# Constant set-up split between GpSimd and Vector, with separate readiness semaphores, in a fused embedding, pairwise-interaction and MLP kernel

A Trainium2 kernel in raw Bass, reviewed for correctness before it was run.

## The reference

~~~python
import numpy as np
import jax
import jax.numpy as jnp
def _softmax(x, axis=-1):
    return jax.nn.softmax(x, axis=axis)
def _gelu(x):
    return jax.nn.gelu(x, approximate=True)
def _silu(x):
    return jax.nn.silu(x)
def _sigmoid(x):
    return jax.nn.sigmoid(x)
def _layernorm(x, axis=-1, eps=1e-05):
    m = jnp.mean(x, axis=axis, keepdims=True)
    v = jnp.var(x, axis=axis, keepdims=True)
    return (x - m) / jnp.sqrt(v + eps)
def _scatter_add(tgt, idx, src, axis=0):
    return tgt.at[idx].add(src)
def _segment_sum(src, seg, n):
    return jax.ops.segment_sum(src, seg, n)
kernel_name = 'mk_dlrm_tower_d1_rec_r8_e1c05f'
def setup_inputs(seed: int=0):
    np.random.seed(seed)
    _w = jnp.asarray
    def _rec_inputs():
        import jax
        import jax.numpy as jnp
        _tk = jax.random.key(seed)
        dense_ctx = jax.random.normal(jax.random.fold_in(_tk, 190), (2048, 16), jnp.float32)
        ids = jnp.stack([jax.random.randint(jax.random.fold_in(_tk, 200 + f), (2048,), 0, v, jnp.int32) for f, v in enumerate([12500, 1000, 1250, 1000, 12500, 12500, 1250, 1250, 12500, 1250, 125000, 125000, 1000, 12500, 1250, 12500, 12500, 12500, 1000, 12500, 1250, 12500, 1250, 1000, 1000, 12500, 12500, 12500, 1000, 1250, 1000, 1250, 1000, 12500, 1250, 1000, 12500, 1250, 1250, 1250])], axis=1)
        tbl_0 = 0.05 * jax.random.normal(jax.random.fold_in(_tk, 500 + 0), (12500, 64), jnp.float32)
        tbl_1 = 0.05 * jax.random.normal(jax.random.fold_in(_tk, 500 + 1), (1000, 64), jnp.float32)
        tbl_2 = 0.05 * jax.random.normal(jax.random.fold_in(_tk, 500 + 2), (1250, 64), jnp.float32)
        tbl_3 = 0.05 * jax.random.normal(jax.random.fold_in(_tk, 500 + 3), (1000, 64), jnp.float32)
        tbl_4 = 0.05 * jax.random.normal(jax.random.fold_in(_tk, 500 + 4), (12500, 64), jnp.float32)
        tbl_5 = 0.05 * jax.random.normal(jax.random.fold_in(_tk, 500 + 5), (12500, 64), jnp.float32)
        tbl_6 = 0.05 * jax.random.normal(jax.random.fold_in(_tk, 500 + 6), (1250, 64), jnp.float32)
        tbl_7 = 0.05 * jax.random.normal(jax.random.fold_in(_tk, 500 + 7), (1250, 64), jnp.float32)
        tbl_8 = 0.05 * jax.random.normal(jax.random.fold_in(_tk, 500 + 8), (12500, 64), jnp.float32)
        tbl_9 = 0.05 * jax.random.normal(jax.random.fold_in(_tk, 500 + 9), (1250, 64), jnp.float32)
        tbl_10 = 0.05 * jax.random.normal(jax.random.fold_in(_tk, 500 + 10), (125000, 64), jnp.float32)
        tbl_11 = 0.05 * jax.random.normal(jax.random.fold_in(_tk, 500 + 11), (125000, 64), jnp.float32)
        tbl_12 = 0.05 * jax.random.normal(jax.random.fold_in(_tk, 500 + 12), (1000, 64), jnp.float32)
        tbl_13 = 0.05 * jax.random.normal(jax.random.fold_in(_tk, 500 + 13), (12500, 64), jnp.float32)
        tbl_14 = 0.05 * jax.random.normal(jax.random.fold_in(_tk, 500 + 14), (1250, 64), jnp.float32)
        tbl_15 = 0.05 * jax.random.normal(jax.random.fold_in(_tk, 500 + 15), (12500, 64), jnp.float32)
        tbl_16 = 0.05 * jax.random.normal(jax.random.fold_in(_tk, 500 + 16), (12500, 64), jnp.float32)
        tbl_17 = 0.05 * jax.random.normal(jax.random.fold_in(_tk, 500 + 17), (12500, 64), jnp.float32)
        tbl_18 = 0.05 * jax.random.normal(jax.random.fold_in(_tk, 500 + 18), (1000, 64), jnp.float32)
        tbl_19 = 0.05 * jax.random.normal(jax.random.fold_in(_tk, 500 + 19), (12500, 64), jnp.float32)
        tbl_20 = 0.05 * jax.random.normal(jax.random.fold_in(_tk, 500 + 20), (1250, 64), jnp.float32)
        tbl_21 = 0.05 * jax.random.normal(jax.random.fold_in(_tk, 500 + 21), (12500, 64), jnp.float32)
        tbl_22 = 0.05 * jax.random.normal(jax.random.fold_in(_tk, 500 + 22), (1250, 64), jnp.float32)
        tbl_23 = 0.05 * jax.random.normal(jax.random.fold_in(_tk, 500 + 23), (1000, 64), jnp.float32)
        tbl_24 = 0.05 * jax.random.normal(jax.random.fold_in(_tk, 500 + 24), (1000, 64), jnp.float32)
        tbl_25 = 0.05 * jax.random.normal(jax.random.fold_in(_tk, 500 + 25), (12500, 64), jnp.float32)
        tbl_26 = 0.05 * jax.random.normal(jax.random.fold_in(_tk, 500 + 26), (12500, 64), jnp.float32)
        tbl_27 = 0.05 * jax.random.normal(jax.random.fold_in(_tk, 500 + 27), (12500, 64), jnp.float32)
        tbl_28 = 0.05 * jax.random.normal(jax.random.fold_in(_tk, 500 + 28), (1000, 64), jnp.float32)
        tbl_29 = 0.05 * jax.random.normal(jax.random.fold_in(_tk, 500 + 29), (1250, 64), jnp.float32)
        tbl_30 = 0.05 * jax.random.normal(jax.random.fold_in(_tk, 500 + 30), (1000, 64), jnp.float32)
        tbl_31 = 0.05 * jax.random.normal(jax.random.fold_in(_tk, 500 + 31), (1250, 64), jnp.float32)
        tbl_32 = 0.05 * jax.random.normal(jax.random.fold_in(_tk, 500 + 32), (1000, 64), jnp.float32)
        tbl_33 = 0.05 * jax.random.normal(jax.random.fold_in(_tk, 500 + 33), (12500, 64), jnp.float32)
        tbl_34 = 0.05 * jax.random.normal(jax.random.fold_in(_tk, 500 + 34), (1250, 64), jnp.float32)
        tbl_35 = 0.05 * jax.random.normal(jax.random.fold_in(_tk, 500 + 35), (1000, 64), jnp.float32)
        tbl_36 = 0.05 * jax.random.normal(jax.random.fold_in(_tk, 500 + 36), (12500, 64), jnp.float32)
        tbl_37 = 0.05 * jax.random.normal(jax.random.fold_in(_tk, 500 + 37), (1250, 64), jnp.float32)
        tbl_38 = 0.05 * jax.random.normal(jax.random.fold_in(_tk, 500 + 38), (1250, 64), jnp.float32)
        tbl_39 = 0.05 * jax.random.normal(jax.random.fold_in(_tk, 500 + 39), (1250, 64), jnp.float32)
        _rk = jax.random.fold_in(_tk, 7)
        W_top1 = 0.0354441 * jax.random.normal(jax.random.fold_in(_tk, 801), (796, 512), jnp.float32)
        W_top2 = 0.0441942 * jax.random.normal(jax.random.fold_in(_tk, 802), (512, 256), jnp.float32)
        W_top3 = 0.0625 * jax.random.normal(jax.random.fold_in(_tk, 803), (256, 1), jnp.float32)
        b_top1 = jnp.zeros((512,), jnp.float32)
        b_top2 = jnp.zeros((256,), jnp.float32)
        return (dense_ctx, ids, tbl_0, tbl_1, tbl_2, tbl_3, tbl_4, tbl_5, tbl_6, tbl_7, tbl_8, tbl_9, tbl_10, tbl_11, tbl_12, tbl_13, tbl_14, tbl_15, tbl_16, tbl_17, tbl_18, tbl_19, tbl_20, tbl_21, tbl_22, tbl_23, tbl_24, tbl_25, tbl_26, tbl_27, tbl_28, tbl_29, tbl_30, tbl_31, tbl_32, tbl_33, tbl_34, tbl_35, tbl_36, tbl_37, tbl_38, tbl_39, W_top1, b_top1, W_top2, b_top2, W_top3)
    dense_ctx, ids, tbl_0, tbl_1, tbl_2, tbl_3, tbl_4, tbl_5, tbl_6, tbl_7, tbl_8, tbl_9, tbl_10, tbl_11, tbl_12, tbl_13, tbl_14, tbl_15, tbl_16, tbl_17, tbl_18, tbl_19, tbl_20, tbl_21, tbl_22, tbl_23, tbl_24, tbl_25, tbl_26, tbl_27, tbl_28, tbl_29, tbl_30, tbl_31, tbl_32, tbl_33, tbl_34, tbl_35, tbl_36, tbl_37, tbl_38, tbl_39, W_top1, b_top1, W_top2, b_top2, W_top3 = _rec_inputs()
    def _L0_rec_setup():
        import jax, jax.numpy as jnp
        import numpy as np
        B, N, E = (1024, 40, 64)
        P = N * (N - 1) // 2
        def _pair_indices(n):
            row, col = ([], [])
            for i in range(n - 1):
                for j in range(i + 1, n):
                    row.append(i)
                    col.append(j)
            return (np.asarray(row), np.asarray(col))
        key = jax.random.key(seed)
        k1, k2 = jax.random.split(key)
        inputs = jax.random.normal(k1, (B, N, E), dtype=jnp.float32)
        std = float(np.sqrt(2.0 / (E + E)))
        param = jax.random.normal(k2, (E, P, E), dtype=jnp.float32) * std
        return {'inputs': inputs, 'param': param}
    _L0_rec_all = _L0_rec_setup()
    _L0_rec_in = {k: v for k, v in _L0_rec_all.items() if k in ('param',)}
    del _L0_rec_all
    return {'dense_ctx': dense_ctx, 'ids': ids, 'tbl_0': tbl_0, 'tbl_1': tbl_1, 'tbl_2': tbl_2, 'tbl_3': tbl_3, 'tbl_4': tbl_4, 'tbl_5': tbl_5, 'tbl_6': tbl_6, 'tbl_7': tbl_7, 'tbl_8': tbl_8, 'tbl_9': tbl_9, 'tbl_10': tbl_10, 'tbl_11': tbl_11, 'tbl_12': tbl_12, 'tbl_13': tbl_13, 'tbl_14': tbl_14, 'tbl_15': tbl_15, 'tbl_16': tbl_16, 'tbl_17': tbl_17, 'tbl_18': tbl_18, 'tbl_19': tbl_19, 'tbl_20': tbl_20, 'tbl_21': tbl_21, 'tbl_22': tbl_22, 'tbl_23': tbl_23, 'tbl_24': tbl_24, 'tbl_25': tbl_25, 'tbl_26': tbl_26, 'tbl_27': tbl_27, 'tbl_28': tbl_28, 'tbl_29': tbl_29, 'tbl_30': tbl_30, 'tbl_31': tbl_31, 'tbl_32': tbl_32, 'tbl_33': tbl_33, 'tbl_34': tbl_34, 'tbl_35': tbl_35, 'tbl_36': tbl_36, 'tbl_37': tbl_37, 'tbl_38': tbl_38, 'tbl_39': tbl_39, 'W_top1': W_top1, 'b_top1': b_top1, 'W_top2': W_top2, 'b_top2': b_top2, 'W_top3': W_top3, 'L0_rec_param': _L0_rec_in['param']}
def reference(dense_ctx, ids, tbl_0, tbl_1, tbl_2, tbl_3, tbl_4, tbl_5, tbl_6, tbl_7, tbl_8, tbl_9, tbl_10, tbl_11, tbl_12, tbl_13, tbl_14, tbl_15, tbl_16, tbl_17, tbl_18, tbl_19, tbl_20, tbl_21, tbl_22, tbl_23, tbl_24, tbl_25, tbl_26, tbl_27, tbl_28, tbl_29, tbl_30, tbl_31, tbl_32, tbl_33, tbl_34, tbl_35, tbl_36, tbl_37, tbl_38, tbl_39, W_top1, b_top1, W_top2, b_top2, W_top3, L0_rec_param):
    import jax
    import jax.numpy as jnp
    def _L0_rec_ref(inputs, param):
        import jax, jax.numpy as jnp
        import numpy as np
        B, N, E = (1024, 40, 64)
        P = N * (N - 1) // 2
        def _pair_indices(n):
            row, col = ([], [])
            for i in range(n - 1):
                for j in range(i + 1, n):
                    row.append(i)
                    col.append(j)
            return (np.asarray(row), np.asarray(col))
        n = inputs.shape[1]
        rowidx, colidx = _pair_indices(n)
        p = inputs[:, rowidx]
        q = inputs[:, colidx]
        out = jnp.einsum('bie,fie,bif->bi', p, param, q)
        return out[:, None, :]
    e = jnp.stack([tbl_0[ids[:, 0]], tbl_1[ids[:, 1]], tbl_2[ids[:, 2]], tbl_3[ids[:, 3]], tbl_4[ids[:, 4]], tbl_5[ids[:, 5]], tbl_6[ids[:, 6]], tbl_7[ids[:, 7]], tbl_8[ids[:, 8]], tbl_9[ids[:, 9]], tbl_10[ids[:, 10]], tbl_11[ids[:, 11]], tbl_12[ids[:, 12]], tbl_13[ids[:, 13]], tbl_14[ids[:, 14]], tbl_15[ids[:, 15]], tbl_16[ids[:, 16]], tbl_17[ids[:, 17]], tbl_18[ids[:, 18]], tbl_19[ids[:, 19]], tbl_20[ids[:, 20]], tbl_21[ids[:, 21]], tbl_22[ids[:, 22]], tbl_23[ids[:, 23]], tbl_24[ids[:, 24]], tbl_25[ids[:, 25]], tbl_26[ids[:, 26]], tbl_27[ids[:, 27]], tbl_28[ids[:, 28]], tbl_29[ids[:, 29]], tbl_30[ids[:, 30]], tbl_31[ids[:, 31]], tbl_32[ids[:, 32]], tbl_33[ids[:, 33]], tbl_34[ids[:, 34]], tbl_35[ids[:, 35]], tbl_36[ids[:, 36]], tbl_37[ids[:, 37]], tbl_38[ids[:, 38]], tbl_39[ids[:, 39]]], axis=1)
    z = _L0_rec_ref(e, L0_rec_param)
    z = z.reshape(z.shape[0], -1)
    h = jnp.concatenate([z, dense_ctx], axis=1)
    h = jnp.maximum(h @ W_top1 + b_top1, 0.0)
    h = jnp.maximum(h @ W_top2 + b_top2, 0.0)
    y = h @ W_top3
    return y
_drawn_inputs = setup_inputs
def setup_inputs(seed=0):
    import zlib
    import numpy as np
    out = dict(_drawn_inputs(seed))
    spreads = {'b_top1': (0.0, 0.1), 'b_top2': (0.0, 0.1)}
    factors = {}
    for name, (base, spread) in spreads.items():
        noise = np.random.default_rng([zlib.crc32(name.encode()), seed]).standard_normal(out[name].shape)
        drawn = base * np.exp(spread * noise) if base else spread * noise
        out[name] = jnp.asarray(drawn.astype(out[name].dtype))
    for name, factor in factors.items():
        out[name] = (out[name] * factor).astype(out[name].dtype)
    return out
~~~

## The kernel before

This version failed with a data race:

~~~text
RaceCondition: Serialization hazard (Pool instruction with Q7 core 4 writing SBUF partitions 64-79 then Pool instruction with Q7 core 0 writing SBUF partitions 64-79): the earlier instruction is Pool instruction #10 and engine Pool is only synchronized with Pool instructions through #8 when the current instruction issues; two Q7 cores both reading, or both writing, the same 16 SBUF partitions at the same time can corrupt data and hang the Pool engine (seen on trn2 hardware). Make the Pool engine wait for the earlier instruction's completion before it issues the current one.
Earlier instruction:
I-213 :  PL TensorScalarAffineSelect out=[dt.float32@ident_set:[[136, 128], [1, 136]]] in=[R[Pool_val_1065353216_214], dt.float32@ident_set:[[136, 128], [1, 136]]] base=8 pattern=[[-1, 136]] channel_multiplier=1 compare_op=AluOpType.not_equal fill_value=nan  update:S[consts_ready]++1
Current instruction:
I-217 :  PL Memset out=[dt.float32@ones_set+3999:[[62, 64], [1, 1]]] mode=Const constant=1065353216  update:S[consts_ready]++1
~~~

~~~python
import numpy as np
import concourse.bass as bass
import concourse.mybir as mybir
FIELDS, E, BATCH, DENSE = 40, 64, 2048, 16
H1, H2 = 512, 256
P = 128
B = 512
CHUNKS = BATCH // B
ROWT = B // P
KP = FIELDS // 2
TILES = [(k, i) for k in range(KP) for i in range(2 * k + 1)]
NT = len(TILES)
NP = NT // 2
WT = 4
NW = NT // WT
ZT = 64
NZ = -(-NT // ZT)
LAST_ROWS_FREE = 8
G_SLOTS, Q_SLOTS, W_SLOTS, T_SLOTS, R_SLOTS = 10, 4, 5, 2, 4
W_ON_VECTOR = (1, 3)
W_ON_POOL = tuple(s for s in range(W_SLOTS) if s not in W_ON_VECTOR)
RED_LAG = 2
def pair_index(i, j):
    return i * FIELDS - i * (i + 1) // 2 + j - i - 1
def z_row(t, half):
    block, u = divmod(t, ZT)
    return block * P + 32 * (u % 4) + 2 * (u // 4) + half
def prep_at(k):
    return max(0, (k * k - 12) // 2)
def build(nc, dense_t, ids, tables, w_tiles, w1, b1, w2, b2, w3, y):
    from contextlib import ExitStack
    f32, f32r, i32 = mybir.dt.float32, mybir.dt.float32r, mybir.dt.int32
    ALU, ACT = mybir.AluOpType, mybir.ActivationFunctionType
    with ExitStack() as ctx:
        def sb(name, shape, dt=f32):
            return ctx.enter_context(nc.sbuf_tensor(name, shape, dt))
        def sem(name):
            return ctx.enter_context(nc.semaphore(name))
        ids_all = sb("ids_all", [P, BATCH // P, FIELDS], i32)
        ids_early = sb("ids_early", [P, ROWT, FIELDS // 2], i32)
        ids_late = sb("ids_late", [P, ROWT, FIELDS // 2], i32)
        rows = sb("rows", [P, G_SLOTS, ROWT, 2 * E])
        ident = sb("ident", [P, 8 + P])
        ones = sb("ones", [P, 62])
        q = sb("q", [P, Q_SLOTS, B])
        p = sb("p", [P, FIELDS, B], f32r)
        w_raw = sb("w_raw", [P, W_SLOTS, WT * P])
        w_hi = sb("w_hi", [P, W_SLOTS, WT * P], f32r)
        w_lo = sb("w_lo", [P, W_SLOTS, WT * P], f32r)
        product = sb("product", [P, R_SLOTS, 2, B])
        z = sb("z", [P, NZ, B])
        dense_sb = sb("dense_sb", [DENSE, B])
        w1_sb = sb("w1_sb", [P, NZ, H1])
        w2_sb = sb("w2_sb", [P, H1 // P, H2])
        w3_sb = sb("w3_sb", [P, H2 // P])
        b1_sb = sb("b1_sb", [P, H1 // P])
        b2_sb = sb("b2_sb", [P, H2 // P])
        h1 = sb("h1", [P, H1 // P, B])
        h2 = sb("h2", [P, H2 // P, B])
        y_sb = sb("y_sb", [1, B])
        t_ps = ctx.enter_context(nc.psum_tensor("t_ps", [P, T_SLOTS, 2, B], f32))
        z_ps = ctx.enter_context(nc.psum_tensor("z_ps", [P, 2, B], f32))
        x_ps = ctx.enter_context(nc.psum_tensor("x_ps", [P, 2, B], f32))
        ids_in = sem("ids_in")
        layers_in = sem("layers_in")
        dense_in = sem("dense_in")
        y_out = sem("y_out")
        consts_ready = sem("consts_ready")
        ids_ready = sem("ids_ready")
        lookups_begun = sem("lookups_begun")
        raw_in = [sem(f"raw_in{s}") for s in range(W_SLOTS)]
        rows_in = [sem(f"rows_in{s}") for s in range(G_SLOTS)]
        x_ready = sem("x_ready")
        lo_vector = sem("lo_vector")
        lo_pool = sem("lo_pool")
        FREE_X, FREE_V, FREE_P = G_SLOTS, len(W_ON_VECTOR), len(W_ON_POOL)
        e_hi = sem("e_hi")
        e_ready = sem("e_ready")
        hi_ready = sem("hi_ready")
        t_ready = sem("t_ready")
        product_ready = sem("product_ready")
        summed = sem("summed")
        z_ready = sem("z_ready")
        layer_ps = sem("layer_ps")
        layer_sb = sem("layer_sb")
        PIECES = H1 // P + H2 // P + 1
        block = ctx.enter_context(nc.Block())
        def lo_of(g):
            turn, s = divmod(g, W_SLOTS)
            if s in W_ON_VECTOR:
                return lo_vector, len(W_ON_VECTOR) * KW, len(W_ON_VECTOR) * turn + W_ON_VECTOR.index(s), FREE_V
            return lo_pool, len(W_ON_POOL) * KW, len(W_ON_POOL) * turn + W_ON_POOL.index(s), FREE_P
        KW = NW // W_SLOTS
        @block.sync
        def _(sp):
            sp.dma_start(ids_all[:], ids.rearrange("(t p) f -> p t f", p=P)).then_inc(ids_in, 16)
            def load_granules(c, j):
                for s in range(W_SLOTS):
                    free, _, n, _ = lo_of(s)
                    per_turn = len(W_ON_VECTOR) if s in W_ON_VECTOR else len(W_ON_POOL)
                    sp.wait_ge(free, c * (per_turn * KW) + j * per_turn + (n + 1))
                    col = j * (W_SLOTS * WT * P) + s * WT * P
                    for half in range(2):
                        sp.dma_start(w_raw[64 * half:64 * half + 64, s, :], w_tiles[:, bass.ds(col, WT * P)])\
                          .then_inc(raw_in[s], 16)
            load_granules(0, 0)
            sp.dma_start(w1_sb[:], w1).then_inc(layers_in, 16)
            sp.dma_start(b1_sb[:], b1).then_inc(layers_in, 16)
            sp.dma_start(w2_sb[:], w2).then_inc(layers_in, 16)
            sp.dma_start(b2_sb[:], b2).then_inc(layers_in, 16)
            sp.dma_start(w3_sb[:], w3).then_inc(layers_in, 16)
            with sp.Fori(1, KW) as j:
                load_granules(0, j)
            with sp.Fori(1, CHUNKS) as c:
                with sp.Fori(0, KW) as j:
                    load_granules(c, j)
        @block.gpsimd
        def _(pool):
            def copy_ids(c, late, nth):
                dst = ids_late if late else ids_early
                src = ids_all[:, bass.ds(c * ROWT, ROWT), (FIELDS // 2) * late:(FIELDS // 2) * (late + 1)]
                nc.gpsimd.tensor_copy(dst[:], src).then_inc(ids_ready, 1)
                pool.wait_ge(ids_ready, nth)
                pool.sem_inc(lookups_begun, 1)
            def lookup(c, k, m):
                t, h = divmod(m, 2)
                if m == 0:
                    pool.wait_ge(x_ready, c * KP + (k + 1))
                    pool.sem_inc(lookups_begun, 1)
                late, col = divmod(2 * k + h, FIELDS // 2)
                idx = (ids_late if late else ids_early)[:, t, col:col + 1]
                nc.gpsimd.indirect_dma_start(
                    rows[:, k % G_SLOTS, t, h * E:(h + 1) * E], None, tables[2 * k + h],
                    bass.IndirectOffsetOnAxis(idx, axis=0)).then_inc(rows_in[k % G_SLOTS], 16)
            def low_weights(c, g):
                s = g % W_SLOTS
                pool.wait_ge(hi_ready, c * NW + (g + 1))
                nc.gpsimd.tensor_tensor(w_lo[:, s, :], w_raw[:, s, :], w_hi[:, s, :].bitcast(f32),
                                        ALU.subtract).then_inc(lo_pool, 1)
            def chunk(c, first, last):
                for n in range(NP):
                    if n == 0 and not first:
                        copy_ids(c, 1, c * 2 + 2)
                    if n == NP // 2 and not last:
                        copy_ids(c + 1, 0, c * 2 + 3)
                    for k in range(KP):
                        for m in range(2 * ROWT):
                            if k >= KP // 2 or first:
                                at = (k - KP // 2) * 10 + m if not first else min(max(0, (k * k - 12) // 2 - 12), 9 * k)
                                if at == n:
                                    lookup(c, k, m)
                            if k < KP // 2 and not last and NP // 2 + 10 * k + m == n:
                                lookup(c + 1, k, m)
                    for g in range(NW):
                        if g % W_SLOTS in W_ON_POOL and max(0, 2 * g - 5) == n:
                            low_weights(c, g)
            pool.wait_ge(ids_in, 16)
            copy_ids(0, 0, 1)
            copy_ids(0, 1, 2)
            pool.sem_inc(lo_pool, FREE_P)
            nc.gpsimd.memset(ident[:], 0.0).then_inc(consts_ready, 1)
            nc.gpsimd.memset(ones[:], 0.0).then_inc(consts_ready, 1)
            pool.wait_ge(consts_ready, 2)
            nc.gpsimd.affine_select(out=ident[:], in_=ident[:], compare_op=ALU.not_equal, fill=1.0, base=8,
                                    pattern=[[-1, 8 + P]], channel_multiplier=1).then_inc(consts_ready, 1)
            nc.gpsimd.memset(ones[0:64, 30:31], 1.0).then_inc(consts_ready, 1)
            nc.gpsimd.memset(ones[64:128, 31:32], 1.0).then_inc(consts_ready, 1)
            chunk(0, True, False)
            with pool.Fori(1, CHUNKS - 1) as c:
                chunk(c, False, False)
            chunk(CHUNKS - 1, False, True)
        @block.scalar
        def _(act):
            def high_parts(c, k):
                act.wait_ge(x_ready, c * KP + (FREE_X + k + 1))
                if k >= Q_SLOTS:
                    act.wait_ge(product_ready, c * NP + (k - Q_SLOTS + 1) ** 2 // 2 + 1)
                x = x_ps[:, k % 2, :]
                nc.scalar.copy(q[:, k % Q_SLOTS, :], x)
                nc.scalar.copy(p[0:64, 2 * k, :], x[0:64, :])
                nc.scalar.copy(p[64:128, 2 * k + 1, :], x[64:128, :]).then_inc(e_hi, 1)
            def high_weights(c, g):
                s = g % W_SLOTS
                if g >= W_SLOTS:
                    act.wait_ge(t_ready, c * NP + 2 * (g - W_SLOTS) + 2)
                act.wait_ge(raw_in[s], c * (32 * KW) + 32 * (g // W_SLOTS + 1))
                nc.scalar.copy(w_hi[:, s, :], w_raw[:, s, :]).then_inc(hi_ready, 1)
            def keep_z(c, block_):
                act.wait_ge(summed, c * NP + min((block_ + 1) * ZT // 2, NP))
                nc.scalar.copy(z[:, block_, :], z_ps[:, block_ % 2, :]).then_inc(z_ready, 1)
            with act.Fori(0, CHUNKS) as c:
                act.dma_start(dense_sb[:], dense_t[:, bass.ds(c * B, B)]).then_inc(dense_in, 16)
                for n in range(NP):
                    for k in range(KP):
                        if prep_at(k) == n:
                            high_parts(c, k)
                    for g in range(NW):
                        if max(0, 2 * g - 6) == n:
                            high_weights(c, g)
                    for blk in range(NZ - 1):
                        if (blk + 1) * ZT // 2 + RED_LAG + 1 == n:
                            keep_z(c, blk)
                keep_z(c, NZ - 1)
                act.wait_ge(layers_in, 80)
                for m in range(H1 // P):
                    act.wait_ge(layer_ps, c * PIECES + (m + 1))
                    nc.scalar.activation(h1[:, m, :], x_ps[:, m % 2, :], ACT.Relu, bias=b1_sb[:, m:m + 1])\
                      .then_inc(layer_sb, 1)
                for m in range(H2 // P):
                    act.wait_ge(layer_ps, c * PIECES + (H1 // P + m + 1))
                    nc.scalar.activation(h2[:, m, :], x_ps[:, m % 2, :], ACT.Relu, bias=b2_sb[:, m:m + 1])\
                      .then_inc(layer_sb, 1)
                act.wait_ge(layer_ps, c * PIECES + PIECES)
                act.wait_ge(y_out, c * 16)
                nc.scalar.copy(y_sb[:], x_ps[0:1, 0, :]).then_inc(layer_sb, 1)
                act.wait_ge(layer_sb, c * PIECES + PIECES)
                act.dma_start(y[:, bass.ds(c * B, B)], y_sb[:]).then_inc(y_out, 16)
            act.wait_ge(y_out, 16 * CHUNKS)
        @block.vector
        def _(dve):
            def low_parts(c, k):
                dve.wait_ge(e_hi, c * KP + (k + 1))
                x = x_ps[:, k % 2, :]
                nc.vector.tensor_tensor(p[64:128, 2 * k, :], x[0:64, :], p[0:64, 2 * k, :].bitcast(f32),
                                        ALU.subtract)
                nc.vector.tensor_tensor(p[0:64, 2 * k + 1, :], x[64:128, :],
                                        p[64:128, 2 * k + 1, :].bitcast(f32), ALU.subtract).then_inc(e_ready, 1)
            def low_weights(c, g):
                s = g % W_SLOTS
                dve.wait_ge(hi_ready, c * NW + (g + 1))
                nc.vector.tensor_tensor(w_lo[:, s, :], w_raw[:, s, :], w_hi[:, s, :].bitcast(f32),
                                        ALU.subtract).then_inc(lo_vector, 1)
            def products(c, n):
                k0, k1 = TILES[2 * n][0], TILES[2 * n + 1][0]
                if n >= R_SLOTS:
                    dve.wait_ge(summed, c * NP + (n - R_SLOTS + 1))
                dve.wait_ge(t_ready, c * NP + (n + 1))
                out, t = product[:, n % R_SLOTS, :, :], t_ps[:, n % T_SLOTS, :, :]
                if k0 == k1:
                    both = q[:, k0 % Q_SLOTS:k0 % Q_SLOTS + 1, :].to_broadcast([P, 2, B])
                    nc.vector.tensor_tensor(out, t, both, ALU.mult).then_inc(product_ready, 1)
                else:
                    nc.vector.tensor_tensor(out[:, 0, :], t[:, 0, :], q[:, k0 % Q_SLOTS, :], ALU.mult)
                    nc.vector.tensor_tensor(out[:, 1, :], t[:, 1, :], q[:, k1 % Q_SLOTS, :], ALU.mult)\
                      .then_inc(product_ready, 1)
            dve.sem_inc(lo_vector, FREE_V)
            with dve.Fori(0, CHUNKS) as c:
                for n in range(NP):
                    for k in range(KP):
                        if prep_at(k) == n:
                            low_parts(c, k)
                    for g in range(NW):
                        if g % W_SLOTS in W_ON_VECTOR and max(0, 2 * g - 5) == n:
                            low_weights(c, g)
                    products(c, n)
        @block.tensor
        def _(pe):
            def transpose_rows(c, k):
                if k >= 2:
                    pe.wait_ge(e_ready, c * KP + (k - 1))
                pe.wait_ge(rows_in[k % G_SLOTS],
                           c * (KP // G_SLOTS * 128) + 128 * (k // G_SLOTS + 1))
                for t in range(ROWT):
                    last = nc.tensor.transpose(x_ps[:, k % 2, t * P:(t + 1) * P],
                                               rows[:, k % G_SLOTS, t, :], ident[:, 8:8 + P])
                last.then_inc(x_ready, 1)
            def multiply(c, n):
                g = 2 * n // WT
                if 2 * n % WT == 0:
                    done, per_chunk, nth, start = lo_of(g)
                    pe.wait_ge(done, c * per_chunk + (start + nth + 1))
                if n >= T_SLOTS:
                    pe.wait_ge(product_ready, c * NP + (n - T_SLOTS + 1))
                for h in range(2):
                    k, i = TILES[2 * n + h]
                    if i == 0:
                        pe.wait_ge(e_ready, c * KP + (k + 1))
                    w = slice((2 * n + h) % WT * P, ((2 * n + h) % WT + 1) * P)
                    nc.tensor.matmul(t_ps[:, n % T_SLOTS, h, :], w_lo[:, g % W_SLOTS, w], p[:, i, :],
                                     start=True, stop=False)
                    last = nc.tensor.matmul(t_ps[:, n % T_SLOTS, h, :], w_hi[:, g % W_SLOTS, w], p[:, i, :],
                                            start=False, stop=True)
                last.then_inc(t_ready, 1)
            def sum_features(c, n):
                if 2 * n == (NZ - 1) * ZT:
                    pe.wait_ge(dense_in, c * 16 + 16)
                pe.wait_ge(product_ready, c * NP + (n + 1))
                for h in range(2):
                    blk, u = divmod(2 * n + h, ZT)
                    group, s = u % 4, u // 4
                    if u == 0 and blk >= 2:
                        pe.wait_ge(z_ready, c * NZ + (blk - 1))
                    last_of_group = min(ZT, NT - blk * ZT) // 4 - 1
                    last = nc.tensor.matmul(z_ps[32 * group:32 * group + 32, blk % 2, :],
                                            ones[:, 30 - 2 * s:62 - 2 * s], product[:, n % R_SLOTS, h, :],
                                            start=(s == 0), stop=(s == last_of_group))
                    if blk == NZ - 1 and u == 0:
                        nc.tensor.matmul(z_ps[0:32, blk % 2, :], ident[0:DENSE, 0:32], dense_sb[:, :],
                                         start=False, stop=False)
                last.then_inc(summed, 1)
            def layer(c, first_piece, pieces, weights, x, kt):
                for m in range(pieces):
                    piece = first_piece + m
                    if piece >= 2:
                        pe.wait_ge(layer_sb, c * PIECES + (piece - 1))
                    for j in range(kt):
                        last = nc.tensor.matmul(x_ps[:, piece % 2, :], weights[:, j, m * P:(m + 1) * P],
                                                x[:, j, :], start=(j == 0), stop=(j == kt - 1))
                    last.then_inc(layer_ps, 1)
            pe.sem_inc(x_ready, FREE_X)
            pe.wait_ge(consts_ready, 5)
            with pe.Fori(0, CHUNKS) as c:
                pe.wait_ge(layer_sb, c * PIECES)
                for n in range(NP):
                    for k in range(KP):
                        if prep_at(k) == n:
                            transpose_rows(c, k)
                    multiply(c, n)
                    if n >= RED_LAG:
                        sum_features(c, n - RED_LAG)
                for n in range(NP - RED_LAG, NP):
                    sum_features(c, n)
                pe.wait_ge(layers_in, 80)
                pe.wait_ge(z_ready, c * NZ + NZ)
                layer(c, 0, H1 // P, w1_sb, z, NZ)
                pe.wait_ge(layer_sb, c * PIECES + H1 // P)
                layer(c, H1 // P, H2 // P, w2_sb, h1, H1 // P)
                pe.wait_ge(layer_sb, c * PIECES + PIECES - 1)
                for j in range(H2 // P):
                    last = nc.tensor.matmul(x_ps[0:1, 0, :], w3_sb[:, j:j + 1], h2[:, j, :],
                                            start=(j == 0), stop=(j == H2 // P - 1))
                last.then_inc(layer_ps, 1)
def kernel(**inputs):
    import concourse.bacc as bacc
    from concourse.bass_utils import run_bass_kernel_spmd
    a = {n: np.asarray(v) for n, v in inputs.items()}
    param = a["L0_rec_param"]
    w_tiles = np.zeros((E, NT, 2, E), param.dtype)
    w1 = np.zeros((NZ * P, H1), a["W_top1"].dtype)
    for t, (k, i) in enumerate(TILES):
        for half in range(2):
            if i < 2 * k + half:
                w_tiles[:, t, half] = param[:, pair_index(i, 2 * k + half)]
                w1[z_row(t, half)] = a["W_top1"][pair_index(i, 2 * k + half)]
    at = (NZ - 1) * P + LAST_ROWS_FREE
    w1[at:at + DENSE] = a["W_top1"][FIELDS * (FIELDS - 1) // 2:]
    def by_partition(x):
        return np.ascontiguousarray(x.reshape(-1, P, x.shape[-1]).transpose(1, 0, 2))
    arrays = {
        "dense_t": np.ascontiguousarray(a["dense_ctx"].T),
        "ids": np.ascontiguousarray(a["ids"]),
        "w_tiles": w_tiles.reshape(E, NT * P),
        "w1": by_partition(w1),
        "b1": np.ascontiguousarray(a["b_top1"].reshape(-1, P).T),
        "w2": by_partition(a["W_top2"]),
        "b2": np.ascontiguousarray(a["b_top2"].reshape(-1, P).T),
        "w3": np.ascontiguousarray(a["W_top3"].reshape(-1, P).T),
    }
    for f in range(FIELDS):
        arrays[f"tbl_{f}"] = np.ascontiguousarray(a[f"tbl_{f}"])
    nc = bacc.Bacc("TRN2", target_bir_lowering=False, num_devices=1)
    d = {n: nc.dram_tensor(n, v.shape, mybir.dt.from_np(v.dtype), kind="ExternalInput").ap()
         for n, v in arrays.items()}
    y = nc.dram_tensor("y", (1, BATCH), mybir.dt.float32, kind="ExternalOutput").ap()
    build(nc, d["dense_t"], d["ids"], [d[f"tbl_{f}"] for f in range(FIELDS)], d["w_tiles"],
          d["w1"], d["b1"], d["w2"], d["b2"], d["w3"], y)
    r = run_bass_kernel_spmd(nc, [arrays], core_ids=[0])
    return r.results[0]["y"].reshape(BATCH, 1)
~~~

## The change

The kernel gathers 40 embeddings per sample, forms all 780 bilinear pair interactions with split-precision float32r matmuls, and runs a three-layer tower on the result. The change removes the partial-partition memsets from GpSimd: `ones` is now built on Vector behind `ones_ready`. GpSimd builds only `ident`, and waits for `ident_ready` after the memset and again after the `affine_select`. The tensor engine waits for both constants before its first chunk.

~~~diff
--- before.py
+++ after.py
@@ -64,9 +64,10 @@
         ids_in = sem("ids_in")
         layers_in = sem("layers_in")
         dense_in = sem("dense_in")
         y_out = sem("y_out")
-        consts_ready = sem("consts_ready")
+        ident_ready = sem("ident_ready")
+        ones_ready = sem("ones_ready")
         ids_ready = sem("ids_ready")
         lookups_begun = sem("lookups_begun")
         raw_in = [sem(f"raw_in{s}") for s in range(W_SLOTS)]
         rows_in = [sem(f"rows_in{s}") for s in range(G_SLOTS)]
@@ -157,15 +158,13 @@
             pool.wait_ge(ids_in, 16)
             copy_ids(0, 0, 1)
             copy_ids(0, 1, 2)
             pool.sem_inc(lo_pool, FREE_P)
-            nc.gpsimd.memset(ident[:], 0.0).then_inc(consts_ready, 1)
-            nc.gpsimd.memset(ones[:], 0.0).then_inc(consts_ready, 1)
-            pool.wait_ge(consts_ready, 2)
+            nc.gpsimd.memset(ident[:], 0.0).then_inc(ident_ready, 1)
+            pool.wait_ge(ident_ready, 1)
             nc.gpsimd.affine_select(out=ident[:], in_=ident[:], compare_op=ALU.not_equal, fill=1.0, base=8,
-                                    pattern=[[-1, 8 + P]], channel_multiplier=1).then_inc(consts_ready, 1)
-            nc.gpsimd.memset(ones[0:64, 30:31], 1.0).then_inc(consts_ready, 1)
-            nc.gpsimd.memset(ones[64:128, 31:32], 1.0).then_inc(consts_ready, 1)
+                                    pattern=[[-1, 8 + P]], channel_multiplier=1).then_inc(ident_ready, 1)
+            pool.wait_ge(ident_ready, 2)
             chunk(0, True, False)
             with pool.Fori(1, CHUNKS - 1) as c:
                 chunk(c, False, False)
             chunk(CHUNKS - 1, False, True)
@@ -243,8 +242,12 @@
                     nc.vector.tensor_tensor(out[:, 0, :], t[:, 0, :], q[:, k0 % Q_SLOTS, :], ALU.mult)
                     nc.vector.tensor_tensor(out[:, 1, :], t[:, 1, :], q[:, k1 % Q_SLOTS, :], ALU.mult)\
                       .then_inc(product_ready, 1)
             dve.sem_inc(lo_vector, FREE_V)
+            nc.vector.memset(ones[:], 0.0).then_inc(ones_ready, 1)
+            dve.wait_ge(ones_ready, 1)
+            nc.vector.memset(ones[0:64, 30:31], 1.0).then_inc(ones_ready, 1)
+            nc.vector.memset(ones[64:128, 31:32], 1.0).then_inc(ones_ready, 1)
             with dve.Fori(0, CHUNKS) as c:
                 for n in range(NP):
                     for k in range(KP):
                         if prep_at(k) == n:
@@ -307,9 +310,10 @@
                         last = nc.tensor.matmul(x_ps[:, piece % 2, :], weights[:, j, m * P:(m + 1) * P],
                                                 x[:, j, :], start=(j == 0), stop=(j == kt - 1))
                     last.then_inc(layer_ps, 1)
             pe.sem_inc(x_ready, FREE_X)
-            pe.wait_ge(consts_ready, 5)
+            pe.wait_ge(ident_ready, 2)
+            pe.wait_ge(ones_ready, 3)
             with pe.Fori(0, CHUNKS) as c:
                 pe.wait_ge(layer_sb, c * PIECES)
                 for n in range(NP):
                     for k in range(KP):
~~~

## The check

The check is the build for the chip, then a run in the instruction-level simulator with its race detector on. The run must end, and the outputs must be finite and agree with the reference within bounds. The ways it can end:

A. it passes
B. a data race: two accesses to the same memory (SBUF, PSUM or DRAM) that nothing orders, a PSUM bank conflict among them
C. a semaphore race: a wait that different increments can meet, or an increment or clear that is not ordered with a wait and can change what the wait sees
D. deadlock or hang: instructions wait on each other for ever, whether the build finds the cycle, the simulator stops, or the run times out
E. NaN or inf turns up in an output or on the way
F. wrong values: finite, but they differ from the reference by more than the check allows
G. a read of memory that was never written or still holds another tile's data, or an access out of bounds
H. the build refuses the kernel: no space, an operand or instruction that the hardware rules do not allow, or a check of the builder such as low-precision accumulation
I. the chip stops the program with an error

## The review, before the run

**Changed lines.** GpSimd raises `ident_ready` twice, and its memset, `affine_select` and every later compute instruction start at partition 0. The reported core 4 / core 0 overlap is therefore gone. Vector raises `ones_ready` once, waits for 1, then raises it twice more on disjoint halves. PE waits for 2 and 3, exactly the totals. `ident[p, 8+p]` is 1, so `ident[:, 8:8 + P]` is an identity and `ident[0:DENSE, 0:32]` sends dense row p to row 8+p.

**Weights.** There are 400 tiles, NP = 200, NW = 100 and KW = 20.
- `raw_in[s]` gains 32 per turn and 640 per chunk, as ACT waits.
- SP reloads `w_raw` only after the low part of the previous turn, which itself follows the high part through `hi_ready`.
- `w_hi` waits for `2 * (g - W_SLOTS) + 2` tile pairs. At a chunk start the layer waits cover g < 5.

**Gathers.** Each granule adds 8 × 16 = 128 to `rows_in`. With FREE_X = 10, the `x_ready` wait means granule k-10 was transposed before its slot is reused.

Rewriting `ids_early` in chunk 0 at n = 100 looked doubtful, because the direct `x_ready` wait proves only k ≤ 5. GpSimd has also waited `hi_ready` ≥ 53, which ACT raises after `high_parts` of k = 14, so lookups k ≤ 9 have landed. `ids_late` is covered by the wait for 30 at lookup (1, 9).

One doubt remains: lookups follow GpSimd `low_weights` without a wait on `lo_pool`. That matters only if index reads count as cross-core accesses.

**PSUM.**
- `x_ps` is protected by `e_ready` and `layer_sb`.
- `t_ps` is protected by `product_ready`.
- `z_ps` is protected by `z_ready`.
- The four accumulation groups in a `z_ps` bank lie in different quadrants, so each `start` clears only its own zero region (the Trainium skill, "PSUM — Partial Sum Buffer"). The dense matmul follows the `start` of quadrant 0.
- All eight banks are used, and SBUF needs about 210,900 bytes per partition, which fits.

**Buffers and progress.**
- `q` waits for `(k-3)**2//2 + 1` products, enough for the last tile of k-4.
- `product` has four slots and waits for `summed` n-3.
- At n = `prep_at(k)`, Vector has already finished the products that ACT needs. Pool lookups wait only for transposes at the same or earlier steps. No cycle was found.

**Uninitialised data.** Each first `ones` matmul writes all 32 rows. Both halves of `p` are written before `e_ready`. No NaN source was found.

**Arithmetic, the least trusted place.** The reference is `einsum('bie,fie,bif->bi', p, param, q)`, with p the row feature i and q the column feature j. It computes Σ x_i[e] · param[f, pair, e] · x_j[f], so the row feature meets the **last** axis of `param`.

The host code sets `w_tiles[:, t, half] = param[:, pair_index(i, 2 * k + half)]`. Axis 0 (f) becomes the partition and the last axis (e) becomes the stationary column. `matmul` contracts partitions (the Trainium skill, "TensorE: Matmul & The Clock Gate"), and the moving operand is `p[:, i, :]`. So t[e] = Σ_f param[f, pair, e] · x_i[f], which Vector multiplies by `q`, x_j[e].

The kernel therefore computes x_i[f] · param[f, pair, e] · x_j[e], the bilinear form with its matrix transposed. `param` is random and not symmetric. No later line undoes this; `param[:, pair].T` would be needed.

Size of the error:
- z has std about 0.125 × 0.05² × 64 = 0.02, and the wrong z is nearly independent of the right one.
- In layer one, z contributes about 0.02 beside 0.14 from dense and 0.1 from bias, so the error is about 0.028 on 0.175.
- Carried through both ReLU layers, this leaves y off by roughly 12 % of its rms. Values stay finite. The hi/lo splitting suggests a far tighter bound.

The change leaves this line alone, and the earlier run stopped before outputs could be compared.

Chances: A 8, B 8, C 2, D 2, E 1, F 76, G 1, H 1, I 1.

Forecast: F

## The result

The version gave wrong values.

~~~text
output 0 (2048, 1): relative error 1.502e-01 (under 2e-2 is asked for); farthest at (770, 0): 0.10320094227790833 for 0.1502675861120224
~~~

## The repair

A later version passed the same check. Against the failing version:

~~~diff
--- before.py
+++ after.py
@@ -74,7 +74,7 @@
         x_ready = sem("x_ready")
         lo_vector = sem("lo_vector")
         lo_pool = sem("lo_pool")
-        FREE_X, FREE_V, FREE_P = G_SLOTS, len(W_ON_VECTOR), len(W_ON_POOL)
+        FREE_X, FREE_V, FREE_P, FREE_L, FREE_Y = G_SLOTS, len(W_ON_VECTOR), len(W_ON_POOL), 2, 16
         e_hi = sem("e_hi")
         e_ready = sem("e_ready")
         hi_ready = sem("hi_ready")
@@ -187,6 +187,8 @@
             def keep_z(c, block_):
                 act.wait_ge(summed, c * NP + min((block_ + 1) * ZT // 2, NP))
                 nc.scalar.copy(z[:, block_, :], z_ps[:, block_ % 2, :]).then_inc(z_ready, 1)
+            act.sem_inc(layer_sb, FREE_L)
+            act.sem_inc(y_out, FREE_Y)
             with act.Fori(0, CHUNKS) as c:
                 act.dma_start(dense_sb[:], dense_t[:, bass.ds(c * B, B)]).then_inc(dense_in, 16)
                 for n in range(NP):
@@ -210,11 +212,11 @@
                     nc.scalar.activation(h2[:, m, :], x_ps[:, m % 2, :], ACT.Relu, bias=b2_sb[:, m:m + 1])\
                       .then_inc(layer_sb, 1)
                 act.wait_ge(layer_ps, c * PIECES + PIECES)
-                act.wait_ge(y_out, c * 16)
+                act.wait_ge(y_out, c * 16 + FREE_Y)
                 nc.scalar.copy(y_sb[:], x_ps[0:1, 0, :]).then_inc(layer_sb, 1)
-                act.wait_ge(layer_sb, c * PIECES + PIECES)
+                act.wait_ge(layer_sb, c * PIECES + (FREE_L + PIECES))
                 act.dma_start(y[:, bass.ds(c * B, B)], y_sb[:]).then_inc(y_out, 16)
-            act.wait_ge(y_out, 16 * CHUNKS)
+            act.wait_ge(y_out, 16 * CHUNKS + FREE_Y)
         @block.vector
         def _(dve):
             def low_parts(c, k):
@@ -305,7 +307,7 @@
                 for m in range(pieces):
                     piece = first_piece + m
                     if piece >= 2:
-                        pe.wait_ge(layer_sb, c * PIECES + (piece - 1))
+                        pe.wait_ge(layer_sb, c * PIECES + (FREE_L + piece - 1))
                     for j in range(kt):
                         last = nc.tensor.matmul(x_ps[:, piece % 2, :], weights[:, j, m * P:(m + 1) * P],
                                                 x[:, j, :], start=(j == 0), stop=(j == kt - 1))
@@ -314,7 +316,7 @@
             pe.wait_ge(ident_ready, 2)
             pe.wait_ge(ones_ready, 3)
             with pe.Fori(0, CHUNKS) as c:
-                pe.wait_ge(layer_sb, c * PIECES)
+                pe.wait_ge(layer_sb, c * PIECES + FREE_L)
                 for n in range(NP):
                     for k in range(KP):
                         if prep_at(k) == n:
@@ -327,9 +329,9 @@
                 pe.wait_ge(layers_in, 80)
                 pe.wait_ge(z_ready, c * NZ + NZ)
                 layer(c, 0, H1 // P, w1_sb, z, NZ)
-                pe.wait_ge(layer_sb, c * PIECES + H1 // P)
+                pe.wait_ge(layer_sb, c * PIECES + (FREE_L + H1 // P))
                 layer(c, H1 // P, H2 // P, w2_sb, h1, H1 // P)
-                pe.wait_ge(layer_sb, c * PIECES + PIECES - 1)
+                pe.wait_ge(layer_sb, c * PIECES + (FREE_L + PIECES - 1))
                 for j in range(H2 // P):
                     last = nc.tensor.matmul(x_ps[0:1, 0, :], w3_sb[:, j:j + 1], h2[:, j, :],
                                             start=(j == 0), stop=(j == H2 // P - 1))
@@ -344,7 +346,7 @@
     for t, (k, i) in enumerate(TILES):
         for half in range(2):
             if i < 2 * k + half:
-                w_tiles[:, t, half] = param[:, pair_index(i, 2 * k + half)]
+                w_tiles[:, t, half] = param[:, pair_index(i, 2 * k + half)].T
                 w1[z_row(t, half)] = a["W_top1"][pair_index(i, 2 * k + half)]
     at = (NZ - 1) * P + LAST_ROWS_FREE
     w1[at:at + DENSE] = a["W_top1"][FIELDS * (FIELDS - 1) // 2:]
~~~

## Which parts matter

Each of these was run through the same check:

- only the part of the repair at lines 77 to 77 (from `FREE_X, FREE_V, FREE_P = G_SLOTS, len(W_ON_VECTOR), len(W_ON_POOL)`) of the failing version: gave wrong values, as before
- the repair without its part at lines 190 to 190 (from `with act.Fori(0, CHUNKS) as c:`) of the failing version: deadlocked ("DeadlockException: Deadlock detected! / simulate(): machine quiescent with 14 timeline(s) still parked — deadlock: /   core 0 I-2364: parked on SemWait { wait: SyncWait { sync_type: semaphore, id: 123, ant_name: Some("x_ready"), wait_mode: sem_ge_reg, wait_value: None, wait_reg: Some("Activation_tmp_2361") }, receive_overhead_ns: 8 }")
- the repair without its part at lines 213 to 217 (from `act.wait_ge(y_out, c * 16)`) of the failing version: failed with a data race ("RaceCondition: Single-core race (core 0) / READ(y_sb) without proper synchronization with prior op WRITE(y_sb) which is Activation instruction #175, but this READ is only synchronized with Activation instructions through #174. The current op is SDMA packets on HWDGE queue of Activation (qActDynamicHW) engines 0 (#1 on engine 0). / Prior Instruction I-3111 : ACT TensorCopy wait:S[y_out]>=R[Activation_tmp_3108] out=[dt.float32@y_sb_set:[[512, 1], [1, 512]]] in=[dt.float32@x_ps_set:[[1024, 1], [1, 512]]]  update:S[layer_sb]++1")
- the repair without its part at lines 308 to 308 (from `pe.wait_ge(layer_sb, c * PIECES + (piece - 1))`) of the failing version: failed with a data race ("PsumBankConflict: PSUM bank conflict (core 0): Activation READ(x_ps) and the earlier PE WRITE(x_ps) both use PSUM bank 6, partitions 0-31, and nothing orders them: the earlier instruction is PE instruction #1298 and engine Activation is only synchronized with PE instructions through #1288. Two engines may not access one 2048-byte PSUM bank within the same 32-partition quadrant at the same time, reads included and whether or not their bytes overlap (here partitions 0-127 on PE and 0-127 on Activation): the bank is one single-ported RAM per partition and t")
- the repair without its part at lines 317 to 317 (from `pe.wait_ge(layer_sb, c * PIECES)`) of the failing version: failed with a data race ("PsumBankConflict: PSUM bank conflict (core 0): PE WRITE(x_ps) and the earlier Activation READ(x_ps) both use PSUM bank 6, partitions 0-31, and nothing orders them: the earlier instruction is Activation instruction #175 and engine PE is only synchronized with Activation instructions through #174. Two engines may not access one 2048-byte PSUM bank within the same 32-partition quadrant at the same time, reads included and whether or not their bytes overlap (here partitions 0-0 on Activation and 0-127 on PE): the bank is one single-ported RAM per partition a")
- the repair without its part at lines 330 to 347 (from `pe.wait_ge(layer_sb, c * PIECES + H1 // P)`) of the failing version: failed with a data race ("RaceCondition: Single-core race (core 0) / WRITE(h1) without proper synchronization with prior op READ(h1) which is PE instruction #1313, but this WRITE is only synchronized with PE instructions through #1309. / Prior Instruction I-6970 :  PE Matmult out=[dt.float32@x_ps_set:[[1024, 128], [1, 512]]] in=[dt.float32@h1_set+1536:[[2048, 128], [1, 512]], dt.float32@w2_sb_set+768:[[1024, 128], [1, 128]]] start_tensor_calc=False stop_tensor_calc=True tile_size=(128, 128) tile_position=(0, 0)  update:S[layer_ps]++1")

## Why

The fault is in the host code: `w_tiles[:, t, half] = param[:, pair_index(i, 2 * k + half)]`. The slice `param[:, pair]` has axes (f, e), so f becomes the partition of the weight tile and e its column.

The reference is `jnp.einsum('bie,fie,bif->bi', p, param, q)`, where p is the row feature x_i and q the column feature x_j. Each pair must give Σ x_i[e] · param[f, pair, e] · x_j[f].

In the kernel, `multiply` contracts the partition of `w_hi` and `w_lo` with that of `p[:, i, :]`. That gives t[e] = Σ_f param[f, pair, e] · x_i[f]. `products` then multiplies row e of t by `q`, which holds x_j[e]. The result is the bilinear form with its matrix transposed. `param` is drawn at random, so it is not symmetric. No later line exchanges the two axes.

The size agrees with the message. z has a standard deviation of about 64 × 0.125 × 0.05² = 0.02. Over 780 pairs and weights of 0.0354, the pairs contribute about 0.02 to the first layer, beside 0.14 from the dense features and 0.1 from the bias. A nearly independent z makes an error of about 0.02 × √2 = 0.028 on 0.175, or 16 %. The tool reports 1.502e-01 at the output, against a limit of 2e-2. The values are finite, and the run ended with no race reported.

The line is the same in the version before the change, whose run stopped at the GpSimd hazard. The change removed that hazard, and only then were outputs compared. Moving `ones` to Vector did not cause the wrong values.

In the repair, `.T` on that line removes the fault. Partition e now meets x_i[e], t[f] comes out in row f, and x_j[f] multiplies it. This is a cure.

The rest of the repair adds `FREE_L` = 2 to `layer_sb` and `FREE_Y` = 16 to `y_out` once, and raises the waits on them by the same amounts. Each wait still asks for the same instructions to have finished, so this cannot change a value. Defining the constants alone (line 77) gave wrong values as before.

The other partial runs show that the offset must be taken whole:

- **Without line 190** the credits are missing. In code order, PE's `pe.wait_ge(layer_sb, c * PIECES + FREE_L)` stands before its first `transpose_rows`. ACT's wait on `x_ready` in `high_parts` stands before the activations that raise `layer_sb`. PE waits for 2 in the first trip, which only ACT can supply. ACT waits for the 11th `x_ready`, but PE gave only the 10 of `FREE_X`. The message shows ACT parked on `x_ready`.
- **Without lines 213–217, 308, 317 or 330–347** the credits are there but some waits are not raised. Those on `layer_sb` can be met two increments early, and the races on `y_sb`, `x_ps` and `h1` follow.

The run without lines 330–347 also lacks `.T`, but it stopped at the `h1` race before any comparison. So no run isolates `.T`. The smallest repair the arithmetic supports is `.T` alone on the failing version: not run. The offsets without `.T` would be expected to give the same wrong values: not run. What the offsets are good for is not settled by the evidence, since the failing version ran to its end without them.

## On a chip

As far as this fault goes, a chip would also be expected to return wrong finite values, with no error to mark them, because the wrong layout is already in the input array. This rests on the host code and on the Trainium skill, "TensorE: Matmul & The Clock Gate", by which a matmul sums over the partitions of its stationary and moving operands; no chip run is shown.

## The review in hindsight

The review was right, in both the letter and the line. The deciding step was to write the einsum out by index and to follow one weight slice to its partition and column: "the row feature meets the **last** axis of `param`", while the kernel computes "x_i[f] · param[f, pair, e] · x_j[e]". It then looked for a later line that might undo this, found none, and gave `.T` as the remedy, which the repair contains. It also saw that the earlier run had stopped before any output was compared, so a line outside the diff could still be wrong.

Two small flaws remain. Its own figures, 0.028 on 0.175, give 16 %, and the step down to "roughly 12 %" is not worked out; the tool reported 15.0 %. The doubt about lookups that follow `low_weights` without a wait on `lo_pool` was left open; the run reported no race there.

## What to carry to other kernels

When a version stopped at a race, nothing downstream has been compared yet, so the review of its repair must also cover the lines the diff leaves alone. For a bilinear form, name each index of the reference and say which becomes the partition, which the stationary column, and which the row that is multiplied afterwards; with a square weight, a transposed slice fits every shape. When an offset is added to a semaphore, the credit and every wait on it must move together: here, leaving out the credit deadlocked, and leaving out some of the raised waits raced.
